# First raw-Bass version of the S4 long convolution plus per-sample LoRA residual: on-chip kernel generation, Toeplitz matmuls, split fp32r projections, hand-written semaphores on five engines

A Trainium2 kernel in raw Bass, reviewed for correctness before it was run.

## The reference

~~~python
import numpy as np
import jax
import jax.numpy as jnp
def _softmax(x, axis=-1):
    return jax.nn.softmax(x, axis=axis)
def _gelu(x):
    return jax.nn.gelu(x, approximate=True)
def _silu(x):
    return jax.nn.silu(x)
def _sigmoid(x):
    return jax.nn.sigmoid(x)
def _layernorm(x, axis=-1, eps=1e-05):
    m = jnp.mean(x, axis=axis, keepdims=True)
    v = jnp.var(x, axis=axis, keepdims=True)
    return (x - m) / jnp.sqrt(v + eps)
def _scatter_add(tgt, idx, src, axis=0):
    return tgt.at[idx].add(src)
def _segment_sum(src, seg, n):
    return jax.ops.segment_sum(src, seg, n)
kernel_name = 'mk_cond_resid_d2_seqx_r8_51c48e'
def setup_inputs(seed: int=0):
    np.random.seed(seed)
    _w = jnp.asarray
    def _rec_inputs():
        import jax
        import jax.numpy as jnp
        _rk = jax.random.key(seed)
        x = -0.0003929 + 0.9999 * jax.random.normal(jax.random.fold_in(_rk, 1), (128, 32, 512), jnp.float32)
        _lenS = 32 - jax.random.randint(jax.random.fold_in(_rk, 7), (128,), 0, max(1, 32 // 4) + 1, jnp.int32)
        _lenS2 = 32 - jax.random.randint(jax.random.fold_in(_rk, 8), (128,), 0, max(1, 32 // 4) + 1, jnp.int32)
        itok_B_78_3631 = jax.random.randint(jax.random.fold_in(_rk, 11), (128,), 78, 454, jnp.int32)
        itok_B_6_15 = jax.random.randint(jax.random.fold_in(_rk, 12), (128,), 6, 16, jnp.int32)
        return (x, itok_B_78_3631, itok_B_6_15)
    x, itok_B_78_3631, itok_B_6_15 = _rec_inputs()
    def _L0_cond_setup():
        import math
        import jax, jax.numpy as jnp
        import numpy as np
        B, H, N, L = (16, 32, 64, 512)
        DT_MIN, DT_MAX = (0.001, 0.1)
        def _get_kernel(log_dt, C, log_A_real, A_imag, length):
            dt = jnp.exp(log_dt)
            Cc = C[..., 0] + 1j * C[..., 1]
            A = -jnp.exp(log_A_real) + 1j * A_imag
            dtA = A * dt[:, None]
            Ct = Cc * (jnp.exp(dtA) - 1.0) / A
            P = dtA[:, :, None] * jnp.arange(length, dtype=jnp.float32)
            K = 2.0 * jnp.einsum('hn,hnl->hl', Ct, jnp.exp(P)).real
            return K
        key = jax.random.key(seed)
        ks = jax.random.split(key, 5)
        u = jax.random.normal(ks[0], (B, H, L), dtype=jnp.float32)
        log_dt = jax.random.uniform(ks[1], (H,), dtype=jnp.float32) * (math.log(DT_MAX) - math.log(DT_MIN)) + math.log(DT_MIN)
        C = jax.random.normal(ks[2], (H, N, 2), dtype=jnp.float32)
        log_A_real = jnp.log(0.5 * jnp.ones((H, N), dtype=jnp.float32))
        A_imag = math.pi * jnp.broadcast_to(jnp.arange(N, dtype=jnp.float32), (H, N))
        D = jax.random.normal(ks[3], (H,), dtype=jnp.float32)
        length = jax.random.randint(ks[4], (B,), 1, L + 1, dtype=jnp.int32)
        return {'u': u, 'log_dt': log_dt, 'C': C, 'log_A_real': log_A_real, 'A_imag': A_imag, 'D': D, 'length': length}
    _L0_cond_all = _L0_cond_setup()
    _L0_cond_in = {k: v for k, v in _L0_cond_all.items() if k in ('log_dt', 'C', 'log_A_real', 'A_imag', 'D')}
    del _L0_cond_all
    def _L1_cond_setup():
        import jax, jax.numpy as jnp
        import numpy as np
        B, S, D_IN, D_OUT = (4, 256, 512, 512)
        RANK, MAX_LORAS = (16, 32)
        key = jax.random.key(seed)
        ks = jax.random.split(key, 6)
        x = jax.random.normal(ks[0], (B, S, D_IN), dtype=jnp.float32)
        adapter_ids = jax.random.randint(ks[1], (B,), 0, MAX_LORAS)
        base_weight = jax.random.normal(ks[2], (D_OUT, D_IN), dtype=jnp.float32) * D_IN ** (-0.5)
        base_bias = jax.random.normal(ks[3], (D_OUT,), dtype=jnp.float32) * 0.01
        lora_A_w = jax.random.normal(ks[4], (MAX_LORAS, RANK, D_IN), dtype=jnp.float32) * D_IN ** (-0.5)
        lora_B_w = jax.random.normal(ks[5], (MAX_LORAS, D_OUT, RANK), dtype=jnp.float32) * RANK ** (-0.5)
        return {'x': x, 'adapter_ids': adapter_ids, 'base_weight': base_weight, 'base_bias': base_bias, 'lora_A_w': lora_A_w, 'lora_B_w': lora_B_w}
    _L1_cond_all = _L1_cond_setup()
    _L1_cond_in = {k: v for k, v in _L1_cond_all.items() if k in ('base_weight', 'base_bias', 'lora_A_w', 'lora_B_w')}
    del _L1_cond_all
    return {'x': x, 'itok_B_78_3631': itok_B_78_3631, 'itok_B_6_15': itok_B_6_15, 'L0_cond_log_dt': _L0_cond_in['log_dt'], 'L0_cond_C': _L0_cond_in['C'], 'L0_cond_log_A_real': _L0_cond_in['log_A_real'], 'L0_cond_A_imag': _L0_cond_in['A_imag'], 'L0_cond_D': _L0_cond_in['D'], 'L1_cond_base_weight': _L1_cond_in['base_weight'], 'L1_cond_base_bias': _L1_cond_in['base_bias'], 'L1_cond_lora_A_w': _L1_cond_in['lora_A_w'], 'L1_cond_lora_B_w': _L1_cond_in['lora_B_w']}
def reference(x, itok_B_78_3631, itok_B_6_15, L0_cond_log_dt, L0_cond_C, L0_cond_log_A_real, L0_cond_A_imag, L0_cond_D, L1_cond_base_weight, L1_cond_base_bias, L1_cond_lora_A_w, L1_cond_lora_B_w):
    import jax
    import jax.numpy as jnp
    def _L0_cond_ref(u, log_dt, C, log_A_real, A_imag, D, length):
        import math
        import jax, jax.numpy as jnp
        import numpy as np
        B, H, N, L = (16, 32, 64, 512)
        DT_MIN, DT_MAX = (0.001, 0.1)
        def _get_kernel(log_dt, C, log_A_real, A_imag, length):
            dt = jnp.exp(log_dt)
            Cc = C[..., 0] + 1j * C[..., 1]
            A = -jnp.exp(log_A_real) + 1j * A_imag
            dtA = A * dt[:, None]
            Ct = Cc * (jnp.exp(dtA) - 1.0) / A
            P = dtA[:, :, None] * jnp.arange(length, dtype=jnp.float32)
            K = 2.0 * jnp.einsum('hn,hnl->hl', Ct, jnp.exp(P)).real
            return K
        Bq, Hq, Lq = u.shape
        K = _get_kernel(log_dt, C, log_A_real, A_imag, Lq)
        n = 2 * Lq
        kf = jnp.fft.rfft(K, n=n)
        uf = jnp.fft.rfft(u, n=n)
        y = jnp.fft.irfft(uf * kf[None], n=n)[..., :Lq]
        y = y + u * D[:, None]
        mask = (jnp.arange(Lq)[None, :] < length[:, None]).astype(u.dtype)
        return y * mask[:, None, :]
    def _L1_cond_ref(x, adapter_ids, base_weight, base_bias, lora_A_w, lora_B_w):
        import jax, jax.numpy as jnp
        import numpy as np
        B, S, D_IN, D_OUT = (4, 256, 512, 512)
        RANK, MAX_LORAS = (16, 32)
        result = jnp.einsum('bsd,od->bso', x, base_weight) + base_bias
        A = lora_A_w[adapter_ids]
        Bw = lora_B_w[adapter_ids]
        h = jnp.einsum('bsd,brd->bsr', x, A)
        lora_out = jnp.einsum('bsr,bor->bso', h, Bw)
        result = result + lora_out
        return result.astype(x.dtype)
    x = x + _L0_cond_ref(x, L0_cond_log_dt, L0_cond_C, L0_cond_log_A_real, L0_cond_A_imag, L0_cond_D, itok_B_78_3631)
    x = x + _L1_cond_ref(x, itok_B_6_15, L1_cond_base_weight, L1_cond_base_bias, L1_cond_lora_A_w, L1_cond_lora_B_w)
    return x
_drawn_inputs = setup_inputs
def setup_inputs(seed=0):
    import zlib
    import numpy as np
    out = dict(_drawn_inputs(seed))
    spreads = {'L0_cond_log_A_real': (-0.6931471824645996, 0.2)}
    factors = {'L1_cond_base_bias': 8.0}
    for name, (base, spread) in spreads.items():
        noise = np.random.default_rng([zlib.crc32(name.encode()), seed]).standard_normal(out[name].shape)
        drawn = base * np.exp(spread * noise) if base else spread * noise
        out[name] = jnp.asarray(drawn.astype(out[name].dtype))
    for name, factor in factors.items():
        out[name] = (out[name] * factor).astype(out[name].dtype)
    return out
~~~

## The kernel

A first version; none has passed the check yet.

The kernel builds the S4 kernel K for all 32 heads on chip from factored exponentials and range-reduced sines, with D folded into K[0]. It stores K zero-padded in DRAM and reads it back as overlapping Toeplitz strips, so the causal convolution becomes four fp32 matmuls per head. The masked result is added to x, and the second layer runs over 32 token tiles. Each operand there is split into fp32r high and low parts, the residual is folded into W as an identity, and LoRA is applied through gathered A and B blocks with a block mask. All five engines are pipelined with hand-counted semaphores.

~~~python
import math
from contextlib import ExitStack
import concourse.bass as bass
from concourse import mybir
F32 = mybir.dt.float32
F32R = mybir.dt.float32r
I32 = mybir.dt.int32
ALU = mybir.AluOpType
ACT = mybir.ActivationFunctionType
P = 128
NB, NH, L = 128, 32, 512
NS = 64
LC = L // P
AD, R = 32, 16
NA, NC = 16, 32
BT = P // NH
NT = NB // BT
BR = BT * R
PAD = P + L
assert NA * NC == L and 2 * NS == P
TWO_PI_HI = 6.28125
TWO_PI_LO = 2 * math.pi - TWO_PI_HI
ROUND = 1.5 * 2.0 ** 23
XS = 4
ZS = 2
TS = 2
BS = 4
OS = 4
def build(nc, x_conv, x_tile, params, phases, d_row, length, ids_row, w_t, bias, a_t, b_rows, out):
    ctx = ExitStack()
    with ctx:
        def sb(name, shape, dt=F32):
            return ctx.enter_context(nc.sbuf_tensor(name, shape, dt))
        def pb(name, shape):
            return ctx.enter_context(nc.psum_tensor(name, shape, F32))
        def sem(name):
            return ctx.enter_context(nc.semaphore(name))
        k_pad = nc.dram_tensor("k_pad", (NH, PAD), F32, kind="Internal").ap()
        par = sb("par", [P, 5, NH])
        ph = sb("ph", [P, 3, 4])
        dt = sb("dt", [P, NH])
        ea = sb("ea", [P, NH])
        zr = sb("zr", [P, NH])
        zi = sb("zi", [P, NH])
        sm = sb("sm", [P, 16, NH])
        li = sb("li", [P, NA + NC], I32)
        lf = sb("lf", [P, NA + NC])
        TA, TC = NH * NA, NH * NC
        gg = sb("gg", [P, NH, NA])
        g2 = sb("g2", [P, NH, NA])
        ee = sb("ee", [P, NH, NC])
        k_sb = sb("k_sb", [NA, NH, NC])
        d_at = sb("d_at", [NA, NH])
        zero = sb("zero", [NH, P])
        pos = sb("pos", [P, LC, NB], I32)
        len_sb = sb("len_sb", [P, NB], I32)
        mask = sb("mask", [P, LC, NB])
        x_in = sb("x_in", [P, XS, L])
        strip = sb("strip", [P, XS, L])
        z_all = sb("z_all", [P, LC, NB, NH])
        scratch = z_all[:, :, :, :].rearrange("p c b h -> p (c b h)")
        mag = scratch[:, 0:TA + TC].rearrange("p (h a) -> p h a", h=NH)
        ang = scratch[:, TA + TC:2 * (TA + TC)]
        o = 2 * (TA + TC)
        red = scratch[:, o:o + 2 * TA + TC]
        o += 2 * TA + TC
        trn = scratch[:, o:o + 2 * TA + TC]
        w_sb = sb("w_sb", [P, LC, L])
        w_hi = sb("w_hi", [P, LC, L], F32R)
        w_lo = sb("w_lo", [P, LC, L], F32R)
        eye = sb("eye", [P, P])
        a_raw = sb("a_raw", [P, AD, LC * R])
        a_hl = sb("a_hl", [P, AD, 2, LC * R], F32R)
        ids = sb("ids", [1, NB], I32)
        id_f = sb("id_f", [1, 2, NB])
        ag = sb("ag", [P, TS, 2, LC, 2, BT, R], F32R)
        own = sb("own", [P, BT, NH])
        bias_sb = sb("bias_sb", [P, L])
        x_t = sb("x_t", [P, TS, L])
        x_hi = sb("x_hi", [P, TS, LC, P], F32R)
        x_lo = sb("x_lo", [P, TS, LC, P], F32R)
        b_raw = sb("b_raw", [BR, BS, L])
        b_hl = sb("b_hl", [P, TS, L], F32R)
        h_m = sb("h_m", [P, TS, P])
        h_hi = sb("h_hi", [P, TS, P], F32R)
        h_lo = sb("h_lo", [BR, TS, P], F32R)
        o_sb = sb("o_sb", [P, OS, L])
        k_ps = pb("k_ps", [P, 2, L])
        z_ps = pb("z_ps", [P, ZS, L])
        y_ps = pb("y_ps", [P, TS, L])
        h_ps = pb("h_ps", [P, TS, L])
        par_in, phase_in, d_in, len_in, ids_in = (sem(n) for n in ("par_in", "phase_in", "d_in", "len_in", "ids_in"))
        w_in, a_in, bias_in = sem("w_in"), sem("a_in"), sem("bias_in")
        x_landed = [sem(f"x_landed{s}") for s in range(XS)]
        strip_landed = [sem(f"strip_landed{s}") for s in range(XS)]
        xt_landed = [sem(f"xt_landed{s}") for s in range(TS)]
        b_landed = [sem(f"b_landed{s}") for s in range(BS)]
        stored = [sem(f"stored{s}") for s in range(OS)]
        k_stored, pad_stored = sem("k_stored"), sem("pad_stored")
        pool_step, dve_step, act_step = sem("pool_step"), sem("dve_step"), sem("act_step")
        counters, exps0, z_ready = sem("counters"), sem("exps0"), sem("z_ready")
        mags, exps1, reduced, sines = sem("mags"), sem("exps1"), sem("reduced"), sem("sines")
        turn_ready = sem("turn_ready")
        factors, k_done, k_ready, zeroed = sem("factors"), sem("k_done"), sem("k_ready"), sem("zeroed")
        mask_ready, conv_done, x1_done = sem("mask_ready"), sem("conv_done"), sem("x1_done")
        z_masked = sem("z_masked")
        w_eye, w_hi_done, w_split = sem("w_eye"), sem("w_hi_done"), sem("w_split")
        a_hi_done, a_split, ids_ready, own_ready = sem("a_hi_done"), sem("a_split"), sem("ids_ready"), sem("own_ready")
        gathered = sem("gathered")
        xhi_done, xlo_done, bhi_done, blo_done = sem("xhi_done"), sem("xlo_done"), sem("bhi_done"), sem("blo_done")
        h_done, hm_done, hhi_done, hlo_done = sem("h_done"), sem("hm_done"), sem("hhi_done"), sem("hlo_done")
        base_done, y_done, o_done = sem("base_done"), sem("y_done"), sem("o_done")
        block = ctx.enter_context(nc.Block())
        @block.sync
        def _(sp):
            sp.dma_start(par[:, :, :], params).then_inc(par_in, 16)
            sp.dma_start(ph[:, :, :], phases).then_inc(phase_in, 16)
            sp.dma_start(ids[:, :], ids_row).then_inc(ids_in, 16)
            sp.wait_ge(zeroed, 2)
            sp.dma_start(d_at[0:1, :], d_row).then_inc(d_in, 16)
            sp.dma_start(k_pad[:, 0:P], zero[:, :]).then_inc(pad_stored, 16)
            sp.dma_start(len_sb[:, :], length.to_broadcast((P, NB))).then_inc(len_in, 16)
            def load_x(h, s):
                sp.dma_start(x_in[:, s, :], x_conv[h]).then_inc(x_landed[s], 16)
            for s in range(XS):
                load_x(s, s)
            sp.dma_start(w_sb[:, :, :], w_t).then_inc(w_in, 16)
            sp.dma_start(a_raw[:, :, :], a_t).then_inc(a_in, 16)
            sp.dma_start(bias_sb[:, :], bias.to_broadcast((P, L))).then_inc(bias_in, 16)
            with sp.Fori(1, NH // XS) as lap:
                for s in range(XS):
                    sp.wait_ge(conv_done, lap * XS + (s + 1 - XS))
                    load_x(lap * XS + s, s)
            sp.wait_ge(ids_ready, 4)
            def load_b(t, s):
                for q in range(BT):
                    i = sp.value_load(ids[0:1, bass.ds(t * BT + q, 1)], min_val=0, max_val=AD - 1)
                    sp.dma_start(b_raw[R * q:R * (q + 1), s, :],
                                 b_rows[bass.ds(i * R, R), :]).then_inc(b_landed[s], 16)
            def load_x_tile(t, s):
                sp.dma_start(x_t[:, s, :], x_tile[t]).then_inc(xt_landed[s], 16)
            def store(t, s):
                sp.wait_ge(o_done, t + 1)
                sp.dma_start(out[bass.ds(t * P, P), :], o_sb[:, s, :]).then_inc(stored[s], 16)
            for t in range(TS):
                load_x_tile(t, t)
            for t in range(BS):
                load_b(t, t)
            for t in range(TS, BS):
                sp.wait_ge(xlo_done, t + (1 - TS))
                load_x_tile(t, t % TS)
            with sp.Fori(1, NT // BS) as lap:
                for s in range(BS):
                    t = lap * BS + s
                    sp.wait_ge(bhi_done, t + (1 - BS))
                    sp.wait_ge(blo_done, t + (1 - BS))
                    load_b(t, s)
                    sp.wait_ge(xlo_done, t + (1 - TS))
                    load_x_tile(t, s % TS)
                    store(t - BS, s)
            for s in range(OS):
                store(NT - OS + s, s)
            for s in range(OS):
                sp.wait_ge(stored[s], 16 * (NT // OS))
        @block.gpsimd
        def _(pool):
            steps = [0]
            def link(ins):
                steps[0] += 1
                ins.then_inc(pool_step, 1)
                pool.wait_ge(pool_step, steps[0])
            nc.gpsimd.iota(li[:, 0:NA], pattern=[[NC, NA]], base=0, channel_multiplier=0)
            nc.gpsimd.iota(li[:, NA:NA + NC], pattern=[[1, NC]], base=0,
                           channel_multiplier=0).then_inc(counters, 1)
            nc.gpsimd.memset(d_at[:, :], 0.0).then_inc(zeroed, 1)
            nc.gpsimd.memset(zero[:, :], 0.0).then_inc(zeroed, 1)
            pool.wait_ge(turn_ready, 1)
            pool.wait_ge(z_ready, 1)
            nc.gpsimd.tensor_tensor(mag[:, :, :], zr[:, :].unsqueeze(2).to_broadcast((P, NH, NA + NC)),
                                    lf[:, :].unsqueeze(1).to_broadcast((P, NH, NA + NC)),
                                    ALU.mult).then_inc(mags, 1)
            nc.gpsimd.iota(pos[:, :, :], pattern=[[P, LC], [0, NB]], base=0,
                           channel_multiplier=1).then_inc(counters, 1)
            link(nc.gpsimd.memset(eye[:, :], 0.0))
            link(nc.gpsimd.affine_select(out=eye[:, :], in_=eye[:, :], compare_op=ALU.not_equal, fill=1.0,
                                         base=0, pattern=[[-1, P]], channel_multiplier=1))
            link(nc.gpsimd.memset(own[:, :, :], 1.0))
            for o in (0, BR):
                half = own[o:o + BR, :, :]
                link(nc.gpsimd.affine_select(out=half, in_=half, compare_op=ALU.is_ge, fill=0.0, base=0,
                                             pattern=[[-R, BT], [0, NH]], channel_multiplier=1))
                nc.gpsimd.affine_select(out=half, in_=half, compare_op=ALU.is_ge, fill=0.0, base=R - 1,
                                        pattern=[[R, BT], [0, NH]], channel_multiplier=-1).then_inc(own_ready, 1)
                pool.wait_ge(own_ready, 1 + o // BR)
            pool.wait_ge(w_in, 16)
            for c in range(LC):
                d = w_sb[:, c, c * P:(c + 1) * P]
                nc.gpsimd.tensor_tensor(d, d, eye[:, :], ALU.add).then_inc(w_eye, 1)
            pool.wait_ge(a_hi_done, 1)
            nc.gpsimd.tensor_tensor(a_hl[:, :, 1, :], a_raw[:, :, :], a_hl[:, :, 0, :].bitcast(F32),
                                    ALU.subtract).then_inc(a_split, 1)
            pool.wait_ge(w_hi_done, 1)
            pool.wait_ge(w_eye, LC)
            nc.gpsimd.tensor_tensor(w_lo[:, :, :], w_sb[:, :, :], w_hi[:, :, :].bitcast(F32),
                                    ALU.subtract).then_inc(w_split, 1)
            pool.wait_ge(a_split, 1)
            pool.wait_ge(ids_ready, 4)
            def gather(t, s):
                for q in range(BT):
                    i = pool.value_load(ids[0:1, bass.ds(t * BT + q, 1)], min_val=0, max_val=AD - 1)
                    src = a_hl[:, bass.ds(i, 1), :, :].bitcast(F32).rearrange("p o e (c r) -> p (o e c) r", c=LC)
                    for d in range(2):
                        last = nc.gpsimd.tensor_copy(
                            ag[:, s, :, :, d, q, :].rearrange("p e c r -> p (e c) r"), src)
                last.then_inc(gathered, 1)
            for t in range(TS):
                gather(t, t)
            with pool.Fori(1, NT // TS) as lap:
                for s in range(TS):
                    pool.wait_ge(h_done, lap * TS + (s + 1 - TS))
                    gather(lap * TS + s, s)
        @block.scalar
        def _(act):
            act.wait_ge(par_in, 16)
            nc.scalar.activation(dt[:, :], par[:, 4, :], ACT.Exp).then_inc(exps0, 1)
            nc.scalar.activation(ea[:, :], par[:, 0, :], ACT.Exp).then_inc(exps0, 1)
            act.wait_ge(z_ready, 1)
            nc.scalar.activation(sm[:, 0, :], zr[:, :], ACT.Exp).then_inc(exps1, 1)
            act.wait_ge(mags, 1)
            nc.scalar.activation(mag[:, :, :], mag[:, :, :], ACT.Exp).then_inc(exps1, 1)
            act.wait_ge(phase_in, 16)
            act.wait_ge(reduced, 1)
            nc.scalar.activation(sm[:, 1:3, :], sm[:, 3:5, :], ACT.Sin).then_inc(sines, 1)
            for n, (o, e) in enumerate(((0, TA), (TA, 2 * TA), (2 * TA, 2 * TA + TC))):
                act.wait_ge(reduced, n + 2)
                nc.scalar.activation(trn[:, o:e], red[:, o:e], ACT.Sin, bias=ph[:, n, 0:1]).then_inc(sines, 1)
            def load_strip(h, s):
                row = k_pad[bass.ds(h, 1), 1:1 + L]
                src = bass.AP(tensor=row.tensor, offset=row.offset, ap=[[1, P], [1, L]])
                act.dma_start(strip[:, s, :], src).then_inc(strip_landed[s], 16)
            act.wait_ge(a_in, 16)
            nc.scalar.activation(a_hl[:, :, 0, :], a_raw[:, :, :], ACT.Copy).then_inc(a_hi_done, 1)
            act.wait_ge(w_eye, LC)
            nc.scalar.activation(w_hi[:, :, :], w_sb[:, :, :], ACT.Copy).then_inc(w_hi_done, 1)
            act.wait_ge(k_ready, 2)
            act.dma_start(k_pad[:, P:PAD].rearrange("h (a c) -> a h c", a=NA), k_sb[:, :, :]).then_inc(k_stored, 16)
            act.wait_ge(k_stored, 16)
            act.wait_ge(pad_stored, 16)
            for s in range(XS):
                load_strip(s, s)
            with act.Fori(1, NH // XS) as lap:
                for s in range(XS):
                    act.wait_ge(conv_done, lap * XS + (s + 1 - XS))
                    load_strip(lap * XS + s, s)
            def tile_in(t, s, first):
                act.wait_ge(x1_done, t + 1)
                if not first:
                    act.wait_ge(base_done, t + (1 - TS))
                act.activation(x_hi[:, s % TS, :, :].rearrange("p c n -> p (c n)"), x_t[:, s % TS, :],
                               ACT.Copy).then_inc(xhi_done, 1)
            def tile_b(t, s, lap, first):
                act.wait_ge(b_landed[s % BS], 16 * BT * (lap + 1))
                if not first:
                    act.wait_ge(y_done, t + (1 - TS))
                act.activation(b_hl[0:BR, s % TS, :], b_raw[:, s % BS, :], ACT.Copy).then_inc(bhi_done, 1)
            def tile_h(t, s, first):
                act.wait_ge(hm_done, t + 1)
                if not first:
                    act.wait_ge(y_done, t + (1 - TS))
                act.activation(h_hi[:, s % TS, :], h_m[:, s % TS, :], ACT.Copy).then_inc(hhi_done, 1)
            tile_in(0, 0, True)
            tile_b(0, 0, 0, True)
            for t in range(1, BS):
                tile_in(t, t, t < TS)
                tile_h(t - 1, t - 1, t - 1 < TS)
                tile_b(t, t, 0, t < TS)
            with act.Fori(1, NT // BS) as lap:
                for s in range(BS):
                    t = lap * BS + s
                    tile_in(t, s, False)
                    tile_h(t - 1, s + BS - 1, False)
                    tile_b(t, s, lap, False)
            tile_h(NT - 1, BS - 1, False)
        @block.vector
        def _(dve):
            steps = [0]
            def link(ins):
                steps[0] += 1
                ins.then_inc(dve_step, 1)
                dve.wait_ge(dve_step, steps[0])
            V = nc.vector
            dve.wait_ge(counters, 1)
            V.tensor_copy(lf[:, :], li[:, :]).then_inc(turn_ready, 1)
            dve.wait_ge(par_in, 16)
            dve.wait_ge(exps0, 2)
            V.scalar_tensor_tensor(zr[:, :], ea[:, :], -1.0, dt[:, :], ALU.mult, ALU.mult).then_inc(z_ready, 1)
            link(V.tensor_tensor(zi[:, :], par[:, 1, :], dt[:, :], ALU.mult))
            dve.wait_ge(turn_ready, 1)
            V.tensor_tensor(ang[:, 0:TA].rearrange("p (h a) -> p h a", a=NA),
                            zi[:, :].unsqueeze(2).to_broadcast((P, NH, NA)),
                            lf[:, 0:NA].unsqueeze(1).to_broadcast((P, NH, NA)), ALU.mult).then_inc(dve_step, 1)
            link(V.tensor_tensor(ang[:, TA:TA + TC].rearrange("p (h a) -> p h a", a=NC),
                                 zi[:, :].unsqueeze(2).to_broadcast((P, NH, NC)),
                                 lf[:, NA:NA + NC].unsqueeze(1).to_broadcast((P, NH, NC)), ALU.mult))
            steps[0] += 1
            dve.wait_ge(dve_step, steps[0])
            def reduce_angle(dst, tmp, src, phase, turns, lo, hi):
                link(V.tensor_scalar(tmp, src, 1 / (2 * math.pi), turns, ALU.mult, ALU.add))
                link(V.tensor_scalar(tmp, tmp, ROUND, -ROUND, ALU.add, ALU.add))
                link(V.scalar_tensor_tensor(dst, tmp, -TWO_PI_HI, src, ALU.mult, ALU.add))
                link(V.scalar_tensor_tensor(dst, tmp, -TWO_PI_LO, dst, ALU.mult, ALU.add))
                return V.tensor_scalar(dst, dst, lo, hi, ALU.max, ALU.min)
            PI = 3.1415925
            link(reduce_angle(sm[:, 3, :], sm[:, 5, :], zi[:, :], 0.0, 0.0, -PI, PI))
            link(reduce_angle(sm[:, 6, :], sm[:, 5, :], zi[:, :], 0.0, 0.25, -PI - math.pi / 2, PI - math.pi / 2))
            link(V.tensor_scalar(sm[:, 4, :], sm[:, 6, :], math.pi / 2, PI, ALU.add, ALU.min))
            V.tensor_scalar(sm[:, 4, :], sm[:, 4, :], -PI, None, ALU.max).then_inc(reduced, 1)
            dve.wait_ge(phase_in, 16)
            for n, (src, o) in enumerate(((ang[:, 0:TA], 0), (ang[:, 0:TA], TA), (ang[:, TA:TA + TC], 2 * TA))):
                w = src.shape[1]
                reduce_angle(red[:, o:o + w], trn[:, o:o + w], src, None, ph[:, n, 1:2],
                             ph[:, n, 2:3], ph[:, n, 3:4]).then_inc(reduced, 1)
            nr, ni, den, t1, t2, qr, qi = (sm[:, k, :] for k in (7, 8, 9, 10, 11, 12, 13))
            cr, ci = sm[:, 14, :], sm[:, 15, :]
            ai = par[:, 1, :]
            dve.wait_ge(exps1, 1)
            dve.wait_ge(sines, 1)
            link(V.tensor_tensor(nr, sm[:, 0, :], sm[:, 2, :], ALU.mult))
            link(V.tensor_scalar(nr, nr, -1.0, None, ALU.add))
            link(V.tensor_tensor(ni, sm[:, 0, :], sm[:, 1, :], ALU.mult))
            link(V.tensor_tensor(t1, ea[:, :], ea[:, :], ALU.mult))
            link(V.tensor_tensor(t2, ai, ai, ALU.mult))
            link(V.tensor_tensor(t1, t1, t2, ALU.add))
            link(V.reciprocal(den, t1))
            link(V.tensor_tensor(t1, nr, ea[:, :], ALU.mult))
            link(V.tensor_tensor(t2, ni, ai, ALU.mult))
            link(V.tensor_tensor(t2, t2, t1, ALU.subtract))
            link(V.scalar_tensor_tensor(qr, t2, 2.0, den, ALU.mult, ALU.mult))
            link(V.tensor_tensor(t1, ni, ea[:, :], ALU.mult))
            link(V.tensor_tensor(t2, nr, ai, ALU.mult))
            link(V.tensor_tensor(t2, t2, t1, ALU.add))
            link(V.scalar_tensor_tensor(qi, t2, -2.0, den, ALU.mult, ALU.mult))
            link(V.tensor_tensor(t1, par[:, 2, :], qr, ALU.mult))
            link(V.tensor_tensor(t2, par[:, 3, :], qi, ALU.mult))
            link(V.tensor_tensor(cr, t1, t2, ALU.subtract))
            link(V.tensor_tensor(t1, par[:, 2, :], qi, ALU.mult))
            link(V.tensor_tensor(t2, par[:, 3, :], qr, ALU.mult))
            link(V.tensor_tensor(ci, t1, t2, ALU.add))
            f1 = trn[:, 0:TA].rearrange("p (h a) -> p h a", a=NA)
            f2 = trn[:, TA:2 * TA].rearrange("p (h a) -> p h a", a=NA)
            fe = trn[:, 2 * TA:2 * TA + TC].rearrange("p (h a) -> p h a", a=NC)
            dve.wait_ge(exps1, 2)
            dve.wait_ge(sines, 3)
            link(V.tensor_tensor(gg[:, :, :], f1, cr.unsqueeze(2).to_broadcast((P, NH, NA)), ALU.mult))
            link(V.tensor_tensor(g2[:, :, :], f2, ci.unsqueeze(2).to_broadcast((P, NH, NA)), ALU.mult))
            link(V.tensor_tensor(gg[:, :, :], gg[:, :, :], g2[:, :, :], ALU.add))
            V.tensor_tensor(gg[:, :, :], gg[:, :, :], mag[:, :, 0:NA], ALU.mult).then_inc(factors, 1)
            dve.wait_ge(sines, 4)
            V.tensor_tensor(ee[:, :, :], fe, mag[:, :, NA:NA + NC], ALU.mult).then_inc(factors, 1)
            dve.wait_ge(k_done, 1)
            link(V.tensor_copy(k_sb[:, :, :], k_ps[0:NA, :, :].rearrange("p u (h c) -> p (u h) c", c=NC)))
            k_0 = k_sb[:, :, 0]
            dve.wait_ge(d_in, 16)
            V.tensor_tensor(k_0, k_0, d_at[:, :], ALU.add).then_inc(k_ready, 2)
            dve.wait_ge(ids_in, 16)
            V.tensor_scalar(id_f[:, 0, :], ids[:, :], 0.0, float(AD), ALU.is_lt, ALU.mult).then_inc(ids_ready, 1)
            dve.wait_ge(ids_ready, 1)
            V.tensor_tensor(id_f[:, 1, :], ids[:, :], id_f[:, 0, :], ALU.add).then_inc(ids_ready, 1)
            dve.wait_ge(ids_ready, 2)
            V.tensor_scalar(id_f[:, 0, :], id_f[:, 1, :], 0.0, float(AD - 1), ALU.max, ALU.min).then_inc(ids_ready, 1)
            dve.wait_ge(ids_ready, 3)
            V.tensor_copy(ids[:, :], id_f[:, 0, :]).then_inc(ids_ready, 1)
            dve.wait_ge(counters, 2)
            dve.wait_ge(len_in, 16)
            link(V.tensor_tensor(mask[:, :, :], pos[:, :, :],
                                 len_sb[:, :].unsqueeze(1).to_broadcast((P, LC, NB)), ALU.is_lt))
            m2 = mask[:, :, :].rearrange("p c b -> p (c b)")
            def head(h, s):
                dve.wait_ge(conv_done, h + 1)
                V.tensor_tensor(z_all[:, :, :, bass.ds(h, 1)].rearrange("p c b o -> p (c b o)"),
                                z_ps[:, s % ZS, :], m2, ALU.mult).then_inc(z_masked, 1)
            with dve.Fori(0, NH // ZS) as lap:
                for s in range(ZS):
                    head(lap * ZS + s, s)
            def tile_x1(t, s, lap):
                dve.wait_ge(xt_landed[s % TS], 16 * (lap + 1))
                xt = x_t[:, s % TS, :].rearrange("p (c n) -> p c n", c=LC)
                V.tensor_tensor(xt, xt, z_all[:, :, bass.ds(t * BT, BT), :].rearrange("p c b h -> p c (b h)"),
                                ALU.add).then_inc(x1_done, 1)
            def tile_in(t, s, first):
                dve.wait_ge(xhi_done, t + 1)
                if not first:
                    dve.wait_ge(base_done, t + (1 - TS))
                V.tensor_tensor(x_lo[:, s % TS, :, :].rearrange("p c n -> p (c n)"), x_t[:, s % TS, :],
                                x_hi[:, s % TS, :, :].rearrange("p c n -> p (c n)").bitcast(F32),
                                ALU.subtract).then_inc(xlo_done, 1)
            def tile_b(t, s, first):
                dve.wait_ge(bhi_done, t + 1)
                if not first:
                    dve.wait_ge(y_done, t + (1 - TS))
                V.tensor_tensor(b_hl[BR:P, s % TS, :], b_raw[:, s % BS, :],
                                b_hl[0:BR, s % TS, :].bitcast(F32), ALU.subtract).then_inc(blo_done, 1)
            def tile_h(t, s, first):
                dve.wait_ge(h_done, t + 1)
                V.tensor_tensor(h_m[:, s % TS, :], h_ps[:, s % TS, 0:P],
                                own[:, :, :].rearrange("p b h -> p (b h)"), ALU.mult).then_inc(hm_done, 1)
                dve.wait_ge(hhi_done, t + 1)
                if not first:
                    dve.wait_ge(y_done, t + (1 - TS))
                V.tensor_tensor(h_lo[:, s % TS, :], h_m[0:BR, s % TS, :],
                                h_hi[0:BR, s % TS, :].bitcast(F32), ALU.subtract).then_inc(hlo_done, 1)
            def tile_out(t, s, lap, first):
                dve.wait_ge(y_done, t + 1)
                if not first:
                    dve.wait_ge(stored[s % OS], 16 * lap)
                V.tensor_tensor(o_sb[:, s % OS, :], y_ps[:, s % TS, :], bias_sb[:, :],
                                ALU.add).then_inc(o_done, 1)
            dve.wait_ge(own_ready, 2)
            dve.wait_ge(bias_in, 16)
            dve.wait_ge(z_masked, NH)
            def step(t, s, lap, free, out_free):
                last = isinstance(t, int) and t >= NT
                if not isinstance(t, int) or t >= 2:
                    tile_out(t - 2, s - 2, lap if s >= 2 else lap - 1, out_free)
                if not last:
                    tile_x1(t, s, lap * (OS // TS) + s // TS)
                    tile_in(t, s, free)
                if not isinstance(t, int) or 1 <= t <= NT:
                    tile_h(t - 1, s - 1, isinstance(t, int) and t - 1 < TS)
                if not last:
                    tile_b(t, s, free)
            for s in range(OS):
                step(s, s, 0, s < TS, True)
            for s in range(2):
                step(OS + s, s, 1, False, True)
            for s in range(2, OS):
                step(OS + s, s, 1, False, False)
            with dve.Fori(2, NT // OS) as lap:
                for s in range(OS):
                    step(lap * OS + s, s, lap, False, False)
            for s in range(2):
                step(NT + s, s, NT // OS, False, False)
        @block.tensor
        def _(pe):
            pe.wait_ge(factors, 2)
            for h in range(NH):
                u, o = divmod(h * NC, L)
                last = nc.tensor.matmul(k_ps[0:NA, u, o:o + NC], gg[:, h, :], ee[:, h, :], start=True, stop=True)
            last.then_inc(k_done, 1)
            def head(s, lap, evacuated):
                pe.wait_ge(x_landed[s], 16 * (lap + 1))
                pe.wait_ge(strip_landed[s], 16 * (lap + 1))
                if evacuated is not None:
                    pe.wait_ge(z_masked, evacuated)
                for m in range(LC):
                    last = nc.tensor.matmul(z_ps[:, s % ZS, m * P:L], strip[:, s, m * P:(m + 1) * P], x_in[:, s, 0:L - m * P],
                                            start=(m == 0), stop=(m == LC - 1))
                last.then_inc(conv_done, 1)
            for s in range(XS):
                head(s, 0, s + 1 - ZS if s >= ZS else None)
            with pe.Fori(1, NH // XS) as lap:
                for s in range(XS):
                    head(s, lap, lap * XS + (s + 1 - ZS))
            def tile(t, s, first):
                s %= TS
                pe.wait_ge(gathered, t + 1)
                pe.wait_ge(xhi_done, t + 1)
                pe.wait_ge(xlo_done, t + 1)
                if not first:
                    pe.wait_ge(hm_done, t + (1 - TS))
                terms = [(c, a, x) for c in range(LC) for a, x in ((0, x_hi), (0, x_lo), (1, x_hi))]
                for n, (c, a, x) in enumerate(terms):
                    last = nc.tensor.matmul(h_ps[:, s, 0:P], ag[:, s, a, c, :, :, :].rearrange("p d b r -> p (d b r)"),
                                            x[:, s, c, :], start=(n == 0), stop=(n == len(terms) - 1))
                last.then_inc(h_done, 1)
                if not first:
                    pe.wait_ge(o_done, t + (1 - TS))
                terms = [(c, x, w) for c in range(LC) for x, w in ((x_hi, w_hi), (x_hi, w_lo), (x_lo, w_hi))]
                for n, (c, x, w) in enumerate(terms):
                    last = nc.tensor.matmul(y_ps[:, s, :], x[:, s, c, :], w[:, c, :], start=(n == 0), stop=False)
                last.then_inc(base_done, 1)
                pe.wait_ge(bhi_done, t + 1)
                pe.wait_ge(blo_done, t + 1)
                pe.wait_ge(hhi_done, t + 1)
                pe.wait_ge(hlo_done, t + 1)
                nc.tensor.matmul(y_ps[:, s, :], h_hi[:, s, :], b_hl[:, s, :], start=False, stop=False)
                nc.tensor.matmul(y_ps[:, s, :], h_lo[:, s, :], b_hl[0:BR, s, :],
                                 start=False, stop=True).then_inc(y_done, 1)
            pe.wait_ge(w_hi_done, 1)
            pe.wait_ge(w_split, 1)
            for t in range(TS):
                tile(t, t, True)
            with pe.Fori(1, NT // TS) as lap:
                for s in range(TS):
                    tile(lap * TS + s, s, False)
def kernel(**inputs):
    import numpy as np
    import concourse.bacc as bacc
    from concourse.bass_utils import run_bass_kernel_spmd
    g = {k: np.asarray(v) for k, v in inputs.items()}
    def both(a):
        return np.concatenate([a.T, a.T], axis=0)
    c = g["L0_cond_C"]
    params = np.stack([both(g["L0_cond_log_A_real"]), both(g["L0_cond_A_imag"]), both(c[..., 0]), both(c[..., 1]),
                       np.broadcast_to(g["L0_cond_log_dt"][None, :], (P, NH))], axis=1)
    pi, top = math.pi, 3.1415925
    phases = np.zeros((P, 3, 4), np.float32)
    for half, angles in enumerate(((pi / 2, pi, pi / 2), (0.0, pi / 2, pi))):
        for n, a in enumerate(angles):
            phases[half * NS:(half + 1) * NS, n] = (a, a / (2 * pi), -top - a, top - a)
    arrays = {
        "x_conv": g["x"].transpose(1, 2, 0).reshape(NH, LC, P, NB).transpose(0, 2, 1, 3)[:, ::-1].reshape(NH, P, L),
        "x_tile": g["x"].reshape(NT, P, LC, P).transpose(0, 3, 2, 1).reshape(NT, P, L),
        "params": params,
        "phases": phases,
        "d_row": g["L0_cond_D"].reshape(1, NH),
        "length": g["itok_B_78_3631"].reshape(1, NB),
        "ids_row": g["itok_B_6_15"].reshape(1, NB),
        "w_t": g["L1_cond_base_weight"].T.reshape(LC, P, L).transpose(1, 0, 2),
        "bias": g["L1_cond_base_bias"].reshape(1, L),
        "a_t": g["L1_cond_lora_A_w"].reshape(AD, R, LC, P).transpose(3, 0, 2, 1).reshape(P, AD, LC * R),
        "b_rows": g["L1_cond_lora_B_w"].transpose(0, 2, 1).reshape(AD * R, L),
    }
    arrays = {k: np.ascontiguousarray(v) for k, v in arrays.items()}
    nc = bacc.Bacc("TRN2", target_bir_lowering=False, num_devices=1)
    args = [nc.dram_tensor(k, a.shape, mybir.dt.from_np(a.dtype), kind="ExternalInput").ap()
            for k, a in arrays.items()]
    args.append(nc.dram_tensor("out", (NB * NH, L), F32, kind="ExternalOutput").ap())
    build(nc, *args)
    r = run_bass_kernel_spmd(nc, [arrays], core_ids=[0])
    return r.results[0]["out"].reshape(NB, NH, L)
~~~

## The check

The check is the build for the chip, then a run in the instruction-level simulator with its race detector on. The run must end, and the outputs must be finite and agree with the reference within bounds. The ways it can end:

A. it passes
B. a data race: two accesses to the same memory (SBUF, PSUM or DRAM) that nothing orders, a PSUM bank conflict among them
C. a semaphore race: a wait that different increments can meet, or an increment or clear that is not ordered with a wait and can change what the wait sees
D. deadlock or hang: instructions wait on each other for ever, whether the build finds the cycle, the simulator stops, or the run times out
E. NaN or inf turns up in an output or on the way
F. wrong values: finite, but they differ from the reference by more than the check allows
G. a read of memory that was never written or still holds another tile's data, or an access out of bounds
H. the build refuses the kernel: no space, an operand or instruction that the hardware rules do not allow, or a check of the builder such as low-precision accumulation
I. the chip stops the program with an error

## The review, before the run

**Space.** The SBUF tiles total about 200,880 bytes per partition, z_all being 65,536 of them. That is below the roughly 208 KiB usable according to the Trainium skill (SBUF — State Buffer). PSUM is four tensors of two banks each, exactly 8. The scratch overlay uses 7,168 of z_all's 16,384 elements.

**Scratch reuse.** mag, ang, red and trn live inside z_all. The first z_all write waits on `conv_done`. That chain runs back through strips, `k_ready`, `k_done` and `factors`, so every scratch reader is finished.

**K generation.** Half 0 gives Re U with cos, and half 1 gives Im U with -sin, matching `phases`. The quotient by A matches (-ea - i·ai)/(ea² + ai²). Sine arguments stay legal: for a = π/2 the low clamp plus bias is a tie that rounds to -3.1415925. The ACT writes to trn wait for `reduced >= n + 2`, after DVE's temporary use of it. DVE read-after-write steps use `link`; the uncounted ang increment is absorbed by the extra `steps[0] += 1` and its wait.

**Convolution.** strip[p, j] = K[p + j - 127]. With x reversed inside each 128-chunk, output partition q and column chunk m + c give t - s = m·128 + q - s'. The highest index is 1 + 127 + 511 = 639, inside PAD = 640. The m = 0 matmul covers the whole bank with start, and later ones accumulate on subsets. Slot reuse waits for head h-4 (`conv_done`) and bank reuse for head h-2 (`z_masked`); both counts are right. Strips wait for both `k_stored` and `pad_stored`.

**Tile pipeline.**
- x_t is reloaded after `xlo_done >= t - 1`, which means tile t-2 is finished. ACT's earlier read precedes that transitively.
- x_hi and x_lo are rewritten after `base_done >= t - 1`; both h and base matmuls come before that increment.
- b_raw is reloaded only after `bhi_done` and `blo_done` for tile t-4. Four DMAs add 64 per lap, and ACT waits for `16 * BT * (lap + 1)`, the full sum.
- b_hl, h_hi and h_lo are rewritten after `y_done >= t - 1`.
- h_ps waits for `hm_done`, y_ps for `o_done`, and ag for `h_done`.
- `xt_landed` is awaited at 16·(2·lap + s//2 + 1), which matches t//2 + 1 loads.
- In `tile_out`, negative s maps to the right slot (-2 % 4 = 2), and `lap - 1` gives the right store count. Each store semaphore ends at 128.

**Deadlock.** In step t, DVE publishes x1(t) before `tile_h(t - 1)`, and ACT runs `tile_in(t)` before `tile_h(t - 1)`. y(t-2) needs only work from DVE steps up to t-1. SP loads tile t before it blocks on `store(t - 4)`, whose output DVE makes in step t-2. The last steps drain NT-2 and NT-1. No cycle was found.

**PSUM.** The h and y groups use separate banks, so y's accumulation survives later start flags. No DVE instruction takes two PSUM inputs. The lo half of b_hl has both inputs at partition 0 and only its output at 64, so the mixed-quadrant hazard in the Trainium skill (VectorE: DVE Perf Modes) does not arise.

**Layouts and initialization.** Tokens, (b h) rows, the A and B gathers and the output reshape agree. Every element of ag is written. d_at is zeroed before its DMA.

**Numerics.** Each fp32r product keeps hi·hi, hi·lo and lo·hi. Range reduction is exact through the high part of 2π. The cancellation in `nr` also exists in the reference.

**Least trust.** `load_strip` rebuilds an access pattern from `row.offset`, with a loop register inside it. If the dynamic term were held elsewhere, heads 4 to 31 would read wrong rows. Next is `.then_inc(k_ready, 2)`: the Trainium skill (Trainium Kernel Development and Optimization) says compute semaphores step by 1, so a strict builder could object. The count itself matches `wait_ge(k_ready, 2)`. The merge in `"p c b o -> p (c b o)"` needs the builder to ignore a size-1 dimension. The second half of `own` needs `affine_select` to count channels from the slice start.

Chances: A 0.64, B 0.06, C 0.03, D 0.03, E 0.01, F 0.08, G 0.02, H 0.12, I 0.01.

Forecast: A

## The result

The version passed the check.

## Why

The pass shows that the kernel builds, runs to its end, raises no race and gives output within bounds. The reasons below come from reading the code. The slips named are not run.

**Scratch inside `z_all`.** `mag`, `ang`, `red` and `trn` take the first 7,168 of 16,384 elements. The first z write waits on `conv_done`. Convolution waits on strips, strips on `k_stored`, that store on `act.wait_ge(k_ready, 2)`, and K on `factors`. Every scratch reader is therefore finished. Without the `k_stored` wait, strips could read `k_pad` before K arrived.

**Convolution slots.** `z_ps` has two slots. Head h waits for `z_masked` at h - 1, from `lap * XS + (s + 1 - ZS)`, so head h - 2 has been evacuated. Writing XS for ZS there would wait only for h - 3 and let PE overwrite a slot that DVE still reads.

**Layout of the strips.** With `[:, ::-1]` on x and the row starting at column 1, the product is K[m·128 + q - s']. The largest index is 639 of 640. Starting the row at column 0 would shift every tap by one.

**Order of ACT and DVE in the tile loop.** In DVE's code `tile_in(t)` stands before `tile_h(t - 1)`. In ACT's code `tile_in(t, s, False)` also stands before `tile_h(t - 1, s + BS - 1, False)`. If ACT had the two the other way round, it would wait for `hm_done` at t. DVE publishes that only after waiting for `xhi_done` at t + 1, which ACT would not yet have issued: a deadlock.

**Shared DMA semaphore.** Four loads of B raise one `b_landed[s]`. ACT waits for `16 * BT * (lap + 1)`, the full sum. The next four are issued only after `bhi_done` and `blo_done` for that slot's last tile. A wait of `16 * (lap + 1)` could pass with rows still missing.

**PSUM banks.** `h_ps` is `[P, TS, L]` although only `0:P` is used, so each slot fills one bank. For `h_ps` that is spare room: PE waits for `hlo_done` at t + 1 before it ends tile t, and DVE raises that after its read of the slot, so PE does not write tile t + 1 there while DVE reads tile t. In `y_ps` PE may write tile t + 1 while DVE reads tile t, and each slot there is a full bank. `y_ps` has banks apart from `h_ps`, so PE may also fill one of the two tensors while DVE reads the other. No h start flag falls inside an open y group, because PE ends y's group of tile t before it starts the h group of tile t + 1.

**Output slots.** `tile_out(t - 2, s - 2, lap if s >= 2 else lap - 1, out_free)` waits for exactly the earlier stores of that slot. The two last steps wait for 16·7 on slots 2 and 3.

**Numerics.** The largest angle is at most about π·63·0.1·480, near 9,500 rad, where fp32 rounding is up to 2^-11. That occurs where the decay over dt·l = 48 leaves about e^-24 for a rate near 0.5. With rate 0.5 the rounding error times the decay peaks near 1e-5 per mode. The split products omit only lo·lo.

**Not settled.** The margin to the bounds is not printed. The pass does not show whether each split term is needed. It shows that increments of 2 on `k_ready` were accepted, but not why the builder allows them.

## On a chip

No chip run is shown. The code relies on the Exp and Sin activations and on the rounding that the Copy activation applies when writing float32r, so the pass leaves open whether these match the simulator closely enough on silicon. Speed is also open; this rests on the code alone.

## The review in hindsight

The forecast of A was right. The deciding step was the count of the tile pipeline. For most reused buffers the review named the wait, and for several the tile that it proves finished; for `h_ps`, `y_ps` and `ag` it gave the wait alone, and it did not list `h_m`. It then set the order of `tile_in` and `tile_h` on ACT against DVE in "ACT runs `tile_in(t)` before `tile_h(t - 1)`", which is the order that avoids a deadlock.

None of its doubts stopped the pass. The strip pattern built from `row.offset` under a loop register carried the right rows, since the output agreed. The `.then_inc(k_ready, 2)` that it listed as a possible refusal was accepted. The merge over a size-1 dimension built. The pass alone does not settle whether the second half of `own` counted channels from its slice: with channels counted from partition 0 that half would be all zeros, and only the product of h's high part with B's low part would be lost, which may be too small for the check to see.

One gap is real but small. "Range reduction is exact through the high part of 2π" covers the reduction and leaves out the rounding of the angle fed into it. At about 9,500 rad that rounding is up to 2^-11. The line that builds `ang` and the decay in `mag` would have closed the point, because such angles meet very small magnitudes.

## What to carry to other kernels

In a pipeline with hand-counted semaphores, write down for each reused slot which tile the wait proves finished, including the peeled first and last steps. Where two engines feed each other twice per tile, compare the order of the two stages in both programs. When several DMAs raise one semaphore, wait for the full sum and fence the next group behind its consumers. Give each PSUM slot its own bank when one engine fills a slot while another reads its neighbour.
